# A change to a kernel

A Trainium2 kernel in raw Bass. Each change is traced through the code before it is run; then its result is given, and at the end why.

## The inputs

From the reference program:

~~~python
kernel_name = 'mk_conv_seq_d2_conv_nhwc768_r4_cd877f'
~~~

The reference program's inputs, by name, type and shape:

~~~text
x: float32 [8, 16, 16, 192]
L0_conv_qkv_w: float32 [192, 576]
L0_conv_qkv_b: float32 [576]
L0_conv_proj_w: float32 [192, 192]
L0_conv_proj_b: float32 [192]
L0_conv_rel_pos_h: float32 [27, 16]
L0_conv_rel_pos_w: float32 [27, 16]
L0_conv_norm1_w: float32 [192]
L0_conv_norm1_b: float32 [192]
L0_conv_norm2_w: float32 [192]
L0_conv_norm2_b: float32 [192]
L0_conv_fc1_w: float32 [192, 768]
L0_conv_fc1_b: float32 [768]
L0_conv_fc2_w: float32 [768, 192]
L0_conv_fc2_b: float32 [192]
L1_conv_wq: float32 [192, 576]
L1_conv_bq: float32 [576]
L1_conv_wk: float32 [192, 576]
L1_conv_bk: float32 [576]
L1_conv_wv: float32 [192, 576]
L1_conv_bv: float32 [576]
L1_conv_rel_pos_0: float32 [31, 48]
L1_conv_rel_pos_1: float32 [31, 48]
L1_conv_wo: float32 [576, 192]
L1_conv_bo: float32 [192]
L1_conv_ln1_scale: float32 [192]
L1_conv_ln1_offset: float32 [192]
L1_conv_ln2_scale: float32 [192]
L1_conv_ln2_offset: float32 [192]
L1_conv_w1: float32 [192, 768]
L1_conv_b1: float32 [768]
L1_conv_w2: float32 [768, 192]
L1_conv_b2: float32 [192]
~~~

## The kernel

This version passes the check below. Parts that the changes do not touch are left out, as marked.

~~~python
from contextlib import ExitStack
import numpy as np
import concourse.bass as bass
from concourse import mybir
F32 = mybir.dt.float32
F32R = mybir.dt.float32r
ALU = mybir.AluOpType
ACT = mybir.ActivationFunctionType
AX = mybir.AxisListType
P = 128
B, H, W, C = 8, 16, 16, 192
T = H * W
NT = T // P
CH = C // 2
# ... lines 15 to 17 left out
HEADS = 12
WS = 14
D0 = C // HEADS
D1 = 48
GH0 = CH // D0
NPAIR = HEADS // 2
N0 = WS * WS
HT0 = N0 // 2
NREM = T - N0
EDGE = H - WS
RPAD = 64
K0ROWS = D0 + 2 * WS
KR0ROWS = K0ROWS + 3
K1REL = D1
K1ROWS = K1REL + 2 * H
NEG = -1.0e30
L0_UNITS = [("main", 4 * q + j) if s == 0 else ("rem", 2 * q + j)
            for q in range(3) for s, j in ((0, 0), (0, 1), (1, 0), (0, 2), (0, 3), (1, 1))]
class Img:
    def __init__(self, pair, par):
        self.pair, self.par = pair, par
    def at(self, per, k):
        return self.pair * (2 * per) + (self.par * per + k)
    def counts(self, per, k):
        value = self.at(per, k)
# ... lines 43 to 48 stand in the diff
    def next(self):
        return Img(self.pair, self.par + 1)
    def prev(self):
        return Img(self.pair, self.par - 1)
def image_loop(eng, step):
    step(Img(0, 0), False, True)
    step(Img(0, 1), True, True)
    with eng.Fori(1, B // 2 - 1) as pair:
        step(Img(pair, 0), True, True)
        step(Img(pair, 1), True, True)
# ... lines 59 to 62 left out
def mlp_loop(eng, step):
    step(Img(0, 0), True, True)
    step(Img(0, 1), True, True)
    with eng.Fori(1, B // 2 - 1) as pair:
        step(Img(pair, 0), True, True)
        step(Img(pair, 1), True, True)
    step(Img(B // 2 - 1, 0), True, False)
    step(Img(B // 2 - 1, 1), False, False)
def build(nc, a, out):
    with ExitStack() as ctx:
        def sb(name, shape, dt=F32):
            return ctx.enter_context(nc.sbuf_tensor(name, shape, dt))
        def lent(name, shape):
            with nc.sbuf_tensor(name, shape, F32) as buffer:
                return buffer
        def whole_and_low(name, shape):
            return lent(name, shape), sb(name + "_low", shape, F32R)
        def sem(name):
            return ctx.enter_context(nc.semaphore(name))
        bank = [ctx.enter_context(nc.psum_tensor(f"bank{i}", [P, 512], F32)) for i in range(8)]
        S_BANK, PT_BANK, O_BANK, G_BANK = bank[0:3], bank[3:5], bank[5], bank[6:8]
        Y_BANK = O_BANK
        x_all = sb("x_all", [P, B * NT, C])
# ... lines 86 to 92 stand in the diff
        early = lent("early", [P, sum(early_sizes.values())])
        late_shapes = {"fc1_0": (CH, 2, MLP), "fc1_1": (CH, 2, MLP),
                       "wq1": (CH, 2, HEADS * D1), "wk1": (CH, 2, HEADS * D1), "wv1": (CH, 2, HEADS * D1)}
        high = {name: sb(f"{name}_high", list(shape), F32R) for name, shape in late_shapes.items()}
        relw1 = [sb("relw_h1", [CH, H, 2, H]), sb("relw_w1", [CH, W, 2, W])]
        sb("early_rest", [P, sum(early_sizes.values()) - sum(s_[1] * s_[2] for s_ in late_shapes.values()) - 2 * H * 2 * H])
        def carve(rows, name, *shape):
            at = sum(list(early_sizes.values())[:list(early_sizes).index(name)])
            view = early[0:rows, at:at + early_sizes[name]]
            letters = "abc"[:len(shape)]
            return view.rearrange(f"p ({' '.join(letters)}) -> p {' '.join(letters)}", **dict(zip(letters, shape)))
# ... lines 104 to 107 left out
        wq1, wq1_low = whole_and_low("wq1", [CH, 2, HEADS * D1])
        wk1, wk1_low = whole_and_low("wk1", [CH, 2, HEADS * D1])
        wv1, wv1_low = whole_and_low("wv1", [CH, 2, HEADS * D1])
        wo1 = sb("wo1", [P, NPAIR, C])
# ... lines 112 to 115 left out
        kpad0 = sb("kpad0", [D0, HEADS])
        qb1 = sb("qb1", [CH, NPAIR])
        kb1 = sb("kb1", [CH, NPAIR])
        fc1b = [sb(f"fc1b{l}", [P, NM]) for l in range(2)]
        vb0 = sb("vb0", [P, 3])
        vb1 = sb("vb1", [P, NPAIR])
# ... lines 122 to 127 left out
        blk0 = sb("blk0", [CH, GH0])
        blk1 = sb("blk1", [CH, 2])
        relw = [carve(CH, "relw_h0", WS, GH0, WS), carve(CH, "relw_w0", WS, GH0, WS)] + relw1
# ... lines 131 to 136 left out
        lnst = sb("lnst", [P, NT, 6])
        lnag = sb("lnag", [P, NT, 2])
        lnve = sb("lnve", [P, NT])
        lnrs = sb("lnrs", [P, NT])
        mhalf = sb("mhalf", [P, NT])
        xhat = sb("xhat", [P, NT, C])
        xnT, xnL = whole_and_low("xnT", [CH, 2, T])
# ... lines 144 to 157 stand in the diff
        VR0 = [carve(NREM, f"VR0_{i}", HEADS, 32) for i in range(2)]
        area = sb("area", [P, 2 * NT * HEADS * 64 + (8 + NPAIR) * T])
        PTm0 = area[0:HT0, 0:HEADS * 2 * N0].rearrange("p (h k q) -> p h k q", h=HEADS, k=2)
        hT = [area[:, i * NM * T:(i + 1) * NM * T].rearrange("p (m t) -> p m t", m=NM) for i in range(2)]
        V1 = [area[:, i * 1536:(i + 1) * 1536].rearrange("p (t h d) -> p t h d", t=NT, h=HEADS) for i in range(2)]
        PT1 = area[:, 3072:3072 + 8 * T].rearrange("p (b k q) -> p b k q", b=4, k=2)
        AO1 = area[:, 3072 + 8 * T:3072 + (8 + NPAIR) * T].rearrange("p (q t) -> p q t", q=NPAIR)
        PTr0 = area[0:NREM, HEADS * 2 * N0:HEADS * 2 * N0 + NPAIR * P].rearrange("p (h q) -> p h q", h=NPAIR)
        AO0 = area[:, HEADS * 2 * N0 + NPAIR * P:HEADS * 2 * N0 + NPAIR * P + 3 * T].rearrange("p (q t) -> p q t", q=3)
        relnat = []
        for i, (n, rep, d) in enumerate(((27, GH0, D0), (27, GH0, D0), (31, 2, D1), (31, 2, D1))):
            relnat.append(area[0:n, (16 + i) * P:(16 + i) * P + rep * d].rearrange("r (h d) -> r h d", d=d))
        nmax = sb("nmax", [P, 3, 2])
        esum = sb("esum", [P, 3, 2])
# ... lines 172 to 177 stand in the diff
        ld_w = sem("ld_w")
        ld_later = sem("ld_later")
        ld_zeroed = sem("ld_zeroed")
        ld_odd = sem("ld_odd")
        ld_const = sem("ld_const")
# ... lines 183 to 190 stand in the diff
        prep_pool = sem("prep_pool")
        relw_h0_done = sem("relw_h0_done")
        relw_w0_done = sem("relw_w0_done")
# ... lines 194 to 199 left out
        xdone = [sem(f"xdone{i}") for i in range(4)]
# ... lines 201 to 206 left out
        def table_loads(i, name):
            r_, rep, d = relnat[i].shape
            return [(relnat[i], a[name].unsqueeze(1).broadcast_to([r_, rep, d]))]
# ... lines 210 to 214 left out
        first += [(qb0[:], col(qkvb, 2)), (kb0[:], col(qkvb, 2, C)),
                  (kpad0[:], qkvb[C:2 * C].rearrange("(h d) -> d h", d=D0))]
# ... lines 217 to 219 left out
        later = [(fc1w[0][:], a["L0_conv_fc1_w"].rearrange("(c p) n -> p c n", p=CH)),
# ... lines 221 to 226 left out
                 (qb1[:], col(a["L1_conv_bq"], NPAIR)), (kb1[:], col(a["L1_conv_bk"], NPAIR)),
# ... lines 228 to 233 left out
        for j in range(4):
            late.append((wproj0[32 * j:32 * j + D0, :, :],
                         a["L0_conv_proj_w"].rearrange("(q j d) n -> j d q n", j=4, d=D0)[j]))
            late.append((vb0[32 * j:32 * j + D0, :], qkvb[2 * C:].rearrange("(q j d) -> j d q", j=4, d=D0)[j]))
        for j in range(2):
            late.append((wo1[64 * j:64 * j + D1, :, :],
                         a["L1_conv_wo"].rearrange("(q j d) n -> j d q n", j=2, d=D1)[j]))
# ... lines 241 to 249 stand in the diff
        landed = {e: sem(f"landed_{e}") for e in ("pe", "dve", "pool", "sp")}
        def land(eng, name):
            eng.sem_inc(landed[name], 1)
        class Norm:
# ... lines 254 to 259 left out
            def dve_stats(self, eng, n):
                s, v = self.x_before(n)
                eng.wait_ge(s, v)
                for t in range(NT):
                    nc.vector.bn_stats(lnst[:, t, :], self.x(n, t)).then_inc(self.stats, 1)
                eng.wait_ge(self.stats, n.at(2 * NT, NT))
                land(eng, "dve")
                for t in range(NT):
                    nc.vector.bn_aggr(lnag[:, t, :], lnst[:, t, :]).then_inc(self.stats, 1)
            def x(self, n, t):
                return x_all[:, bass.ds(n.at(NT, t), 1), :].rearrange("p a c -> p (a c)")
            def pool_rstd(self, eng, n):
                eng.wait_ge(self.stats, n.at(2 * NT, 2 * NT))
                land(eng, "pool")
# ... lines 274 to 276 left out
            def dve_xhat(self, eng, n, transposed, per, k):
# ... lines 278 to 280 left out
                for t in range(NT):
                    nc.vector.tensor_scalar(xhat[:, t, :], self.x(n, t), lnag[:, t, 0:1], lnrs[:, t:t + 1],
                                            ALU.subtract, ALU.mult).then_inc(self.xhat, 1)
        class Mlp:
# ... lines 285 to 307 left out
            def pe_norm(self, eng, n):
                for c in range(2):
                    if n.counts(2, 0):
                        eng.wait_ge(self.xn[c], n.at(2, 0))
                    for t in range(NT):
                        eng.wait_ge(self.norm.xhat, n.at(NT, t + 1))
# ... lines 314 to 396 left out
            def run(self, eng, which, between=None, following=None):
# ... lines 398 to 442 left out
                def step(n, has_next, has_second):
                    {"pe": pe_step, "act": act_step, "dve": dve_step}[which](n, has_next, has_second)
                    if between and isinstance(n.pair, int):
                        between(eng, n)
                mlp_loop(eng, step)
            def run_pool(self, eng, between=None, following=None):
                self.norm.pool_rstd(eng, Img(0, 1))
                def step(n, has_next, has_second):
# ... lines 451 to 455 left out
                    if between and isinstance(n.pair, int):
                        between(eng, n)
                mlp_loop(eng, step)
        class Attention:
            def __init__(self, l, x_before, done, units, pv_after):
                self.l, self.done, self.units = l, done, units
                self.norm = Norm(2 * l, x_before)
                self.NU = len(units)
                self.pv_after = pv_after
                tiles = [len(self.tiles(u)) for u in range(self.NU)]
                self.cum = [sum(tiles[:u]) for u in range(self.NU + 1)]
                self.NTL = self.cum[-1]
                self.pt_cum = [[sum(self.pt_engine(v) == e for v in range(u)) for u in range(self.NU + 1)]
                               for e in range(2)]
                s = f"a{l}_"
                self.s_rdy = sem(s + "scores")
# ... lines 472 to 480 left out
                self.xb = sem(s + "xbias")
                self.g_rdy = [sem(s + "g0"), sem(s + "g1")]
# ... lines 483 to 493 stand in the diff
            def dve_max(self, eng, n, u):
                eng.wait_ge(self.s_rdy, n.at(self.NU, u + 1))
                sc = self.score_tiles(u)
                nc.vector.tensor_reduce(nmax[0:sc.shape[0], u % 3, 0:sc.shape[1]], sc, AX.X, ALU.max,
                                        negate=True).then_inc(self.m_rdy, 1)
            def act_exp(self, eng, n, u):
                eng.wait_ge(self.m_rdy, n.at(self.NU, u + 1))
                if n.counts(self.NU, u - 2):
                    eng.wait_ge(self.t_rdy, n.at(self.NU, u - 2))
                sc = self.score_tiles(u)
                rows, k, cols = sc.shape
                for t in range(k):
                    nc.scalar.activation(Pb[u % 3][0:rows, t, 0:cols], sc[:, t, :], ACT.Exp,
                                         bias=nmax[0:rows, u % 3, t:t + 1],
                                         accum_out=esum[0:rows, u % 3, t:t + 1]).then_inc(self.e_rdy, 1)
            def dve_norm(self, eng, n, u):
                rows, _, keep = self.tiles(u)[0]
                k = len(self.tiles(u))
                eng.wait_ge(self.e_rdy, n.at(self.NTL, self.cum[u + 1]))
                nc.vector.reciprocal(rsum[0:rows, u % 3, 0:k], esum[0:rows, u % 3, 0:k]).then_inc(self.r_rdy, 1)
                eng.wait_ge(self.r_rdy, n.at(self.NU, u + 1))
                for t in range(k):
                    nc.vector.tensor_scalar(Pb[u % 3][0:rows, t, 0:keep], Pb[u % 3][0:rows, t, 0:keep],
                                            rsum[0:rows, u % 3, t:t + 1], None, ALU.mult).then_inc(self.p_rdy, 1)
            def pe_probsT(self, eng, n, u):
                eng.wait_ge(self.p_rdy, n.at(self.NTL, self.cum[u + 1]))
                m, v = (n, u - 2) if u >= 2 else (n.prev(), self.NU + u - 2)
# ... lines 521 to 523 left out
                if len(self.tiles(u)) == 1:
                    land(eng, "pe")
                self.emit_probsT(eng, n, u).then_inc(self.t_rdy, 1)
            def pt_out(self, eng, n, u, copy):
                eng.wait_ge(self.t_rdy, n.at(self.NU, u + 1))
# ... lines 529 to 535 left out
            def pe_transpose_x(self, eng, n):
                for c in range(2):
                    self.g_free(eng, n, c, 0)
                    for t in range(NT):
                        eng.wait_ge(self.norm.xhat, n.at(NT, t + 1))
# ... lines 541 to 550 left out
            def dve_xn(self, eng, n):
# ... lines 552 to 555 left out
                nc.vector.tensor_scalar(xnT[:, 1, :], G_BANK[1][0:CH, 0:T], lnw[2 * self.l][:, 1:2],
# ... lines 557 to 564 left out
            def pool_xbias(self, eng, n):
# ... lines 566 to 569 left out
                if isinstance(n.pair, int) and n.pair == 0:
                    eng.wait_ge(obias_done, 2)
                nc.gpsimd.tensor_tensor(xbias[:], x_all[:, bass.ds(n.at(NT, 0), NT), :],
                                        obias[self.l][:].unsqueeze(1).broadcast_to([P, NT, C]),
                                        ALU.add).then_inc(self.xb, 1)
            def dve_back(self, eng, n):
                eng.wait_ge(self.y, n.at(1, 1))
                eng.wait_ge(self.xb, n.at(1, 1))
                nc.vector.tensor_tensor(x_all[:, bass.ds(n.at(NT, 0), NT), :],
                                        Y_BANK[:, 0:NT * C].rearrange("p (t c) -> p t c", t=NT), xbias[:],
                                        ALU.add).then_inc(self.done, 1)
            def run(self, eng, which, meanwhile=None, between={}, started=False, before_v=None, following=None):
# ... lines 582 to 589 left out
                        f(eng, Img(0, 0))
                    if k in between:
                        between[k](eng)
# ... lines 593 to 600 stand in the diff
                else:
                    for u in range(3):
                        self.dve_max(eng, Img(0, 0), u)
                    self.dve_norm(eng, Img(0, 0), 0)
                def step(n, has_prev, has_next):
                    def ahead(u, k):
                        if u + k < self.NU:
                            return n, u + k
                        return (n.next(), u + k - self.NU) if has_next else None
                    for u in range(self.NU):
                        slot(eng, n, u, has_prev, ahead)
# ... lines 612 to 630 left out
            def groups_at(self, n, u, has_prev):
                behind = u - self.VALUES_BEHIND
                if behind < 0:
# ... lines 634 to 642 stand in the diff
                    self.pe_values(eng, m, g)
                if u == self.VALUES_BEHIND and has_prev:
                    self.pe_back(eng, n.prev())
            def act_slot(self, eng, n, u, has_prev, ahead):
                if ahead(u, 2):
                    self.act_exp(eng, *ahead(u, 2))
                if self.pt_engine(u) == 0:
                    self.pt_out(eng, n, u, nc.scalar.copy)
                if u == 2 and ahead(self.NU - 1, 1):
# ... lines 652 to 654 left out
            def dve_slot(self, eng, n, u, has_prev, ahead):
                if ahead(u, 1):
                    self.dve_norm(eng, *ahead(u, 1))
                if self.pt_engine(u) == 1:
                    self.pt_out(eng, n, u, nc.vector.tensor_copy)
                if ahead(u, 3):
                    self.dve_max(eng, *ahead(u, 3))
                for m, g in self.groups_at(n, u, has_prev):
                    self.dve_ao(eng, m, g)
                if u == 1 and ahead(self.NU - 1, 1):
# ... lines 665 to 685 left out
        class Attention0(Attention):
            G_USES = (6, 5)
            G_OUTS = (6, 5)
            V_SLOT = 10
# ... lines 690 to 695 stand in the diff
                kind, h = self.units[u]
                p = n.parity
                if u == 0:
# ... lines 699 to 716 stand in the diff
                if kind == "main":
                    for kc in range(2):
                        for t in range(2):
                            mm = nc.tensor.transpose(ptb[0:HT0, kc * T + t * P:kc * T + (t + 1) * P],
                                                     pb[:, t, kc * HT0:(kc + 1) * HT0], ident[:])
                    return mm
                return nc.tensor.transpose(ptb[0:NREM, 0:P], pb[:, 0, 0:NREM], ident[:])
            def pt_views(self, u):
                kind, h = self.units[u]
                if kind == "main":
                    return (PTm0[:, h, :, :].rearrange("p k (r c) -> p k r c", c=WS),
                            PT_BANK[u % 2][0:HT0, :].rearrange("p (k r c) -> p k r c", k=2, c=W)[:, :, 0:WS, 0:WS])
                return PTr0[:, h, :], PT_BANK[u % 2][0:NREM, 0:P]
            def pt_free(self, u):
                return 3, u // 6 - 2
            def pe_values(self, eng, n, q):
# ... lines 733 to 741 left out
                for kc in range(2):
                    for j in range(4):
                        nc.tensor.matmul(O_BANK[32 * j:32 * j + 32, 0:N0], V0[p][:, kc, 4 * q + j, :],
                                         PTm0[:, 4 * q + j, kc, :], start=(kc == 0), stop=(kc == 1))
                for j in range(4):
                    mm = nc.tensor.matmul(O_BANK[32 * j:32 * j + 32, N0:T], VR0[p][:, 4 * q + j, :],
                                          PTr0[:, 2 * q + j // 2, RPAD * (j % 2):RPAD * (j % 2) + NREM],
                                          start=True, stop=True)
                mm.then_inc(self.pv, 1)
            def ao_view(self, q):
                return AO0[:, q, :].rearrange("p (r c) -> p r c", c=W)
            def act_ao(self, eng, n, q):
# ... lines 754 to 757 left out
                e = EDGE * WS
                parts = ((ao[:, 0:WS, WS:W], N0, e), (ao[:, WS:H, 0:WS], N0 + e, e),
# ... lines 760 to 763 left out
            def dve_ao(self, eng, n, q):
# ... lines 765 to 768 left out
                nc.vector.tensor_copy(self.ao_view(q)[:, 0:WS, 0:WS],
                                      O_BANK[:, 0:N0].rearrange("p (r c) -> p r c", c=WS)).then_inc(self.ao[1], 1)
# ... lines 771 to 807 left out
            def act_q(self, eng, n, g):
                eng.wait_ge(self.g_rdy[0], n.at(6, 2 + g))
                if g == 0:
                    if n.counts(16 * 2 * GH0, 0):
                        eng.wait_ge(self.scat, n.at(16 * 2 * GH0, 0))
# ... lines 813 to 816 left out
            def dve_k(self, eng, n, g):
                eng.wait_ge(self.g_rdy[1], n.at(5, 2 + g))
                if g == 0:
                    if n.counts(16 * 2 * GH0, 0):
                        eng.wait_ge(self.scat, n.at(16 * 2 * GH0, 0))
                nc.vector.tensor_scalar(self.kd[:, g, :], G_BANK[1][0:CH, 0:T], kb0[:, g:g + 1], D0 ** -0.5,
                                        ALU.add, ALU.mult).then_inc(self.g_out[1], 1)
            def pe_v(self, eng, n):
# ... lines 825 to 832 left out
                eng.wait_ge(self.xgath, n.at(3, 3))
# ... lines 834 to 837 left out
            def act_v(self, eng, n):
# ... lines 839 to 841 left out
                nc.scalar.copy(V0[n.parity][:, 0, :, 0:D0], G_BANK[0][0:HT0, 0:C].rearrange("p (h d) -> p h d", d=D0))\
                  .then_inc(self.g_out[0], 1)
                eng.wait_ge(self.g_rdy[0], n.at(6, 6))
                nc.scalar.copy(VR0[n.parity][:, :, 0:D0], G_BANK[0][0:NREM, 0:C].rearrange("p (h d) -> p h d", d=D0))\
                  .then_inc(self.g_out[0], 1)
            def dve_v(self, eng, n):
# ... lines 848 to 850 left out
                nc.vector.tensor_copy(V0[n.parity][:, 1, :, 0:D0],
                                      G_BANK[1][0:HT0, 0:C].rearrange("p (h d) -> p h d", d=D0))\
                  .then_inc(self.g_out[1], 1)
            def pe_rel(self, eng, n, b):
                eng.wait_ge(self.g_out[0], n.at(6, 3))
                if isinstance(n.pair, int) and n.pair == 0:
                    eng.wait_ge(relw_h0_done, WS)
                    eng.wait_ge(relw_w0_done, WS)
                self.g_free(eng, n, b, 3)
                lines = G_BANK[b][0:GH0 * WS, :].rearrange("p (i x) -> p i x", i=H)
                qv = self.qd[:, :, :].rearrange("k g (r c) -> k r g c" if b else "k g (r c) -> k c g r", c=W)
                for i in range(WS):
                    mm = nc.tensor.matmul(lines[:, i:H:WS, :], relw[1 - b][:, i, :, :].rearrange("k h w -> k (h w)"),
                                          qv[:, i:H:WS, :, :], start=True, stop=True)
                mm.then_inc(self.g_rdy[b], 1)
            def dve_rel(self, eng, n):
                eng.wait_ge(self.g_rdy[1], n.at(5, 4))
                if n.counts(16 * 2 * GH0, 0):
                    eng.wait_ge(self.relscat, n.at(16 * 2 * GH0, 0))
                m = GH0 * WS
                nc.vector.tensor_copy(self.reld[0].rearrange("p g (r c) -> p g r c", c=W),
                                      G_BANK[1][0:m, :].rearrange("p (r g c) -> p g r c", g=2, c=W)).then_inc(self.g_out[1], 1)
            def act_rel(self, eng, n):
                eng.wait_ge(self.g_rdy[0], n.at(6, 4))
                if n.counts(16 * 2 * GH0, 0):
                    eng.wait_ge(self.relscat, n.at(16 * 2 * GH0, 0))
                m = GH0 * WS
                nc.scalar.copy(self.reld[1].rearrange("p g (r c) -> p g r c", c=W),
                               G_BANK[0][0:m, :].rearrange("p (c g r) -> p g r c", g=2, r=H)).then_inc(self.g_out[0], 1)
# ... lines 880 to 886 stand in the diff
                    p = n.parity
                    eng.wait_ge(self.g_out[0], n.at(6, 3))
                    land(eng, "sp")
                    eng.wait_ge(self.g_out[1], n.at(5, 3))
                    land(eng, "sp")
# ... lines 892 to 903 stand in the diff
                    land(eng, "sp")
                    self.scatter_rel(eng, p, range(GH0 // 2) if n.index0() else range(GH0))
                image(Img(0, 0))
                after_first()
                image(Img(0, 1))
                with eng.Fori(1, B // 2) as pair:
                    image(Img(pair, 0))
                    image(Img(pair, 1))
            def pool_front(self, eng, n):
                p, e = n.parity, EDGE * WS
# ... lines 914 to 916 left out
                land(eng, "pool")
                cuts = ((0, e, slice(0, WS), slice(WS, W)), (e, 2 * e, slice(WS, H), slice(0, WS)),
                        (2 * e, NREM, slice(WS, H), slice(WS, W)))
                def gather(dst, src, semaphore):
                    v = src.rearrange("p h (r c) -> p h r c", c=W)
                    for lo, hi, r, c in cuts:
                        nc.gpsimd.tensor_copy(dst[:, :, lo:hi].rearrange("p h (r c) -> p h r c", c=c.stop - c.start),
                                              v[:, :, r, c]).then_inc(semaphore, 1)
                gather(xr0[:, :, :], xnT[:, :, :], self.xgath)
                eng.wait_ge(self.scat, n.at(16 * 2 * GH0, 16 * 2 * GH0))
# ... lines 927 to 936 stand in the diff
                self.gath = sem("a0_gather")
                self.xmain = [sem("a0_xm0"), sem("a0_xm1")]
                self.xgath = sem("a0_xgather")
# ... lines 940 to 945 left out
        class Attention1(Attention):
            G_USES = (10, 10)
            G_OUTS = (11, 11)
            V_SLOT = 7
# ... lines 950 to 955 stand in the diff
                p = n.parity
                if u == 0:
                    eng.wait_ge(self.scat, n.at(64, 64))
                    eng.wait_ge(self.relscat, n.at(64, 64))
                    eng.wait_ge(self.relscat_w, n.at(64, 64))
# ... lines 961 to 967 stand in the diff
                        mm = nc.tensor.transpose(PT_BANK[u % 2][:, kc * T + t * P:kc * T + (t + 1) * P],
                                                 Pb[u % 3][:, t, kc * P:(kc + 1) * P], ident[:])
                return mm
            def pt_views(self, u):
                return PT1[:, u % 4, :, :].rearrange("p k q -> p (k q)"), PT_BANK[u % 2][:, 0:2 * T]
            def pt_free(self, u):
                return NPAIR, u // 2 - 1
            def pe_values(self, eng, n, q):
# ... lines 976 to 980 left out
                if n.counts(NPAIR, q):
                    eng.wait_ge(self.ao[0], n.at(NPAIR, q))
                for kc in range(2):
                    for j in range(2):
                        mm = nc.tensor.matmul(O_BANK[64 * j:64 * j + 64, 0:T], V1[p][:, kc, 2 * q + j, :],
                                              PT1[:, (2 * q + j) % 4, kc, :], start=(kc == 0), stop=(kc == 1))
                mm.then_inc(self.pv, 1)
            def act_ao(self, eng, n, q):
                eng.wait_ge(self.pv, n.at(NPAIR, q + 1))
                if n.counts(1, 0):
                    eng.wait_ge(self.y, n.at(1, 0))
                nc.scalar.copy(AO1[:, q, :], O_BANK[:, 0:T]).then_inc(self.ao[0], 1)
            def dve_ao(self, eng, n, q):
                pass
            def pe_back(self, eng, n):
                eng.wait_ge(self.ao[0], n.at(NPAIR, NPAIR))
                if n.counts(1, 0):
                    eng.wait_ge(self.done, n.at(1, 0))
                for t in range(NT):
                    for q in range(NPAIR):
                        mm = nc.tensor.matmul(Y_BANK[:, t * C:(t + 1) * C], AO1[:, q, t * P:(t + 1) * P],
                                              wo1[:, q, :], start=(q == 0), stop=(q == NPAIR - 1))
                mm.then_inc(self.y, 1)
            def act_xn(self, eng, n):
# ... lines 1005 to 1008 left out
                for dst, done in ((xnT, self.x_whole[0]), (xnH, self.g_out[0])):
# ... lines 1010 to 1032 left out
            def act_q(self, eng, n, g):
                eng.wait_ge(self.g_rdy[0], n.at(10, 2 + g))
                if g == 0:
                    if n.counts(64, 0):
                        eng.wait_ge(self.scat, n.at(64, 0))
# ... lines 1038 to 1041 left out
            def dve_k(self, eng, n, g):
                eng.wait_ge(self.g_rdy[1], n.at(10, 2 + g))
                if g == 0:
                    if n.counts(64, 0):
                        eng.wait_ge(self.scat, n.at(64, 0))
# ... lines 1047 to 1061 left out
            def act_v(self, eng, n, t):
                eng.wait_ge(self.g_rdy[0], n.at(10, 9 + t))
                if n.counts(NPAIR, -NPAIR):
                    eng.wait_ge(self.pv, n.at(NPAIR, -NPAIR))
                nc.scalar.copy(*self.v_views(n, t, 0)).then_inc(self.g_out[0], 1)
            def dve_v(self, eng, n, t):
                eng.wait_ge(self.g_rdy[1], n.at(10, 9 + t))
                if n.counts(NPAIR, -NPAIR):
                    eng.wait_ge(self.pv, n.at(NPAIR, -NPAIR))
# ... lines 1071 to 1084 left out
            def rel_views(self, b, s):
                rows = slice(64 * s, 64 * s + 64)
                src = G_BANK[b][rows, 0:8 * 48]
                dst = self.reld[rows, :, :].rearrange("p g (r c) -> p g r c", c=W)
# ... lines 1089 to 1105 left out
            def sp(self, eng):
                def image(n):
                    p = n.parity
                    if n.counts(self.NU, -self.NU):
                        eng.wait_ge(self.s_rdy, n.at(self.NU, -self.NU))
# ... lines 1111 to 1113 left out
                    for j in range(2):
                        eng.dma_start(Q1[p][0:D1, j:HEADS:2, :], self.qd[D1 * j:D1 * (j + 1), :, :]).then_inc(self.scat, 16)
                    eng.wait_ge(self.g_out[1], n.at(11, 7))
                    land(eng, "sp")
                    for j in range(2):
                        eng.dma_start(K1[p][0:D1, j:HEADS:2, :], self.kd[D1 * j:D1 * (j + 1), :, :]).then_inc(self.scat, 16)
# ... lines 1120 to 1125 left out
                with eng.Fori(1, B // 2) as pair:
                    image(Img(pair, 0))
                    image(Img(pair, 1))
            def scatter_rel(self, eng, n, halves):
                for s in halves:
                    for j in range(2):
                        at = K1REL + H * (s // 2)
                        first = 6 * (s % 2) + j
                        eng.dma_start(Q1[n.parity][at:at + H, first:first + 5:2, :],
                                      self.reld[32 * s + H * j:32 * s + H * (j + 1), :, :])\
                           .then_inc((self.relscat, self.relscat_w)[s // 2], 16)
            def pool_front(self, eng, n):
                if n.counts(self.NU, -self.NU):
                    eng.wait_ge(self.s_rdy, n.at(self.NU, -self.NU))
                for b in range(2):
                    eng.wait_ge(self.g_out[b], n.at(11, 9))
                land(eng, "pool")
# ... lines 1143 to 1157 left out
            def setup(self):
# ... lines 1159 to 1165 left out
                self.act_fronts = {2: [self.act_xn], 3: each(self.act_q, (0, 1, 2)), 4: each(self.act_q, (3, 4)),
                                   5: each(self.act_q, (5,)), 6: [self.act_rel], 7: each(self.act_v, (0,)),
                                   8: each(self.act_v, (1,))}
# ... lines 1169 to 1175 stand in the diff
        m1 = Mlp(1, ACT.Gelu_apprx_tanh, xdone[2], xdone[3], True)
        a0.setup()
        a1.setup()
        stages = (a0, m0, a1, m1)
        def stage_start(eng, i):
            if i:
                eng.wait_ge(xdone[i - 1], B)
# ... lines 1183 to 1185 left out
        zero_pad = [QR0[i][0:K0ROWS, :, NREM:RPAD] for i in range(2)]
        zero_v = VR0 + V0
        vbc = [area[:, 0:3 * P].rearrange("p (q m) -> p q m", q=3),
               area[:, 3 * P:(3 + NPAIR) * P].rearrange("p (q m) -> p q m", q=NPAIR)]
        tab_bank = O_BANK
        relw_spec = ((WS, GH0, blk0), (WS, GH0, blk0), (H, 2, blk1), (W, 2, blk1))
        def spread(engine, i):
            win, heads, blk = relw_spec[i]
            for line in range(win):
                row = reltab[i][:, win - 1 - line:2 * win - 1 - line]
                yield engine.tensor_tensor(relw[i][:, line, :, :], row.unsqueeze(1).broadcast_to([CH, heads, win]),
                                           blk[:].unsqueeze(2).broadcast_to([CH, heads, win]), ALU.mult)
        def table_products(layer):
            for i in (2 * layer, 2 * layer + 1):
                n = reltab[i].shape[1]
                nc.tensor.matmul(tab_bank[0:CH, 32 * i:32 * i + n], relnat[i].rearrange("r h d -> r (h d)"),
                                 (flip, flip27)[layer == 0][:], start=True, stop=True).then_inc(prep_pe, 1)
        def pe_meanwhile(pe):
# ... lines 1204 to 1207 left out
            for l, (w, k) in enumerate(((wproj0, 3), (wo1, NPAIR))):
# ... lines 1209 to 1216 left out
        def dve_meanwhile(dve):
# ... lines 1218 to 1221 left out
            for l, (v, k) in enumerate(((vb0, 3), (vb1, NPAIR))):
                nc.vector.tensor_copy(vbc[l], v[:].unsqueeze(2).broadcast_to([P, k, P])).then_inc(prep_dve, 1)
            nc.vector.tensor_scalar(KP0[0:D0], kpad0[:].unsqueeze(2).broadcast_to([D0, HEADS, N0]), D0 ** -0.5, None,
# ... lines 1225 to 1231 left out
        def weights_at(n):
            return {(0, 0): 0, (0, 1): 1, (B // 2 - 1, 0): 2}.get((n.pair, n.par))
# ... lines 1234 to 1242 left out
        def dve_tables1(dve, n):
            if n.pair == 0:
                dve.wait_ge(prep_dve, 4)
                for instruction in spread(nc.vector, 2 + n.par):
                    instruction.then_inc(relw_done, 1)
        @block.sync
        def _(sp):
            sp.dma_start(x_all[:, 0:NT, :], x_view[:, 0:NT, :]).then_inc(ld_x0, 16)
            for dst, src in for_norm:
# ... lines 1252 to 1264 stand in the diff
                    sp.dma_start(dst, src).then_inc(ld_later, 16)
                sp.wait_ge(ld_odd, 16 * len(late_odd))
            a0.sp(sp, load_later)
            stage_start(sp, 1)
            for dst, src in rows1:
                sp.dma_start(dst, src).then_inc(ld_rows1, 16)
            a1.sp(sp)
            with sp.Fori(0, B) as n:
                sp.wait_ge(xdone[3], n + 1)
                sp.dma_start(out_view[:, bass.ds(n * NT, NT), :], x_all[:, bass.ds(n * NT, NT), :]).then_inc(out_done, 16)
            sp.wait_ge(out_done, 16 * B)
# ... lines 1276 to 1282 stand in the diff
                nc.gpsimd.memset(z, 0.0).then_inc(zeroed_pad, 1)
# ... lines 1284 to 1297 stand in the diff
                pool.wait_ge(ld_const, 16 * len(first_rows))
            a0.run_pool(pool, following=lambda e: m0.norm.pool_rstd(e, Img(0, 0)), before_front=tables)
            stage_start(pool, 1)
# ... lines 1301 to 1310 left out
        def _(pe):
# ... lines 1312 to 1315 left out
            a0.run(pe, "pe", pe_meanwhile, {2: tables}, following=lambda e, part: m0.start(e, "pe", a0, part))
# ... lines 1317 to 1319 left out
            pe.wait_ge(relw_done, H + W)
# ... lines 1321 to 1329 left out
        def _(act):
            for dst, src in rest:
                act.dma_start(dst, src).then_inc(ld_w, 16)
# ... lines 1333 to 1335 left out
            def scatter_first(act):
                act.wait_ge(a0.g_out[0], 4)
                act.wait_ge(a0.g_out[1], 4)
                a0.scatter_rel(act, 0, range(GH0 // 2, GH0))
                act.wait_ge(zeroed_v, 4)
            def start_mlp0(act, part):
                act.wait_ge(ld_later, 16 * len(later))
                m0.start(act, "act", a0, part)
            a0.run(act, "act", between={2: loaded, 7: scatter_first}, following=start_mlp0)
            stage_start(act, 1)
            m0.run(act, "act", act_weights1, following=lambda e, part: a1.start(e, "act", m0, part))
            a1.run(act, "act", m1.act_weights, started=True, following=lambda e, part: m1.start(e, "act", a1, part))
            stage_start(act, 3)
# ... lines 1349 to 1355 stand in the diff
                dve.wait_ge(prep_pe, 2)
                for i in (0, 1):
                    nc.vector.tensor_copy(reltab[i][:], tab_bank[0:CH, 32 * i:32 * i + 27]).then_inc(prep_dve, 1)
# ... lines 1359 to 1363 left out
            def start_mlp0(dve, part):
                dve.wait_ge(ld_later, 16 * len(later))
                m0.start(dve, "dve", a0, part)
            a0.run(dve, "dve", dve_meanwhile, {2: tables, 6: zeros_there},
# ... lines 1368 to 1373 left out
def shape_constants():
    c = {"c_ident": np.eye(P), "c_flip31": np.eye(31)[::-1], "c_flip27": np.eye(27)[::-1]}
    ch = np.arange(CH)
    c["c_blk0"] = ch[:, None] // D0 == np.arange(GH0)
    c["c_blk1"] = ch[:, None] // D1 == np.arange(2)
    t = np.arange(T)
    c["c_hot0"] = np.concatenate([np.arange(WS)[:, None] == (t // W) % WS, np.arange(WS)[:, None] == (t % W) % WS])
    c["c_hot1"] = np.concatenate([np.arange(H)[:, None] == t // W, np.arange(W)[:, None] == t % W])
    grid = t.reshape(H, W)
    parts = [grid[:WS, WS:].ravel(), grid[WS:, :WS].ravel(), grid[WS:, WS:].ravel()]
# ... lines 1384 to 1386 left out
    c["c_hotrem"] = np.concatenate([c["c_hot0"][:, rem], mask])
    c["c_qwin"] = np.concatenate([np.arange(3)[:, None] == window, np.zeros((3, RPAD - NREM))], axis=1)
    kh, kw = np.arange(N0) // WS, np.arange(N0) % WS
    pad = [kw >= EDGE, kh >= EDGE, (kh >= EDGE) | (kw >= EDGE)]
    c["c_hotpad"] = np.concatenate([np.arange(WS)[:, None] == kh, np.arange(WS)[:, None] == kw,
# ... lines 1392 to 1406 left out
~~~

## The check

Each version is built for the chip and then run in the instruction-level simulator with its race detector on. The run must end, and the outputs must be finite and agree with the reference within bounds. A version can fail by a data race, a semaphore race, a deadlock, NaN or inf, wrong values, a read of memory that it has not written, or a refusal by the build. The simulator fills memory that was never written with NaN and refuses most reads of bytes that still belong to an earlier tile. The race detector takes semaphore waits and drains, with what follows from them, as order. Queue order serves between TensorE's matmuls and transposes, except in the row-tile case below; on another engine it does not order a compute instruction's write after an earlier compute instruction's read, whatever the distance. It also counts as data races, when nothing orders them, two engines on one PSUM bank and 32-partition quadrant, reads included; two matmuls from different row tiles of one tiling mode into one bank and quadrant; and two Pool instructions in which different Q7 cores both read or both write the same 16 partitions, the cores being counted from each operand's start partition. A wait on an engine's compute instruction covers its earlier compute instructions. Most reads of SBUF or PSUM bytes last written under another tensor's name are refused, padding included.

## Change 1, to the kernel above

~~~diff
--- before.py
+++ after.py
@@ -43,6 +43,8 @@
         return not isinstance(value, int) or value > 0
     def index0(self):
         return isinstance(self.pair, int) and self.pair == 0 and self.par == 0
+    def first_pair(self):
+        return isinstance(self.pair, int) and self.pair == 0 and self.par < 2
     @property
     def parity(self):
         return self.par % 2
@@ -86,7 +88,7 @@
         x_view = a["x"].rearrange("b (t r) w c -> (r w) (b t) c", t=NT)
         out_view = out.rearrange("b (t r) w c -> (r w) (b t) c", t=NT)
         ident = sb("ident", [P, P])
-        early_sizes = {"KP0": HEADS * N0, "QR0_0": HEADS * RPAD, "QR0_1": HEADS * RPAD, "KR0_0": HEADS * NREM,
+        early_sizes = {"QR0_0": HEADS * RPAD, "QR0_1": HEADS * RPAD, "KR0_0": HEADS * NREM,
                        "KR0_1": HEADS * NREM, "V0_0": 2 * HEADS * 32, "V0_1": 2 * HEADS * 32,
                        "VR0_0": HEADS * 32, "VR0_1": HEADS * 32,
                        "relw_h0": WS * GH0 * WS, "relw_w0": WS * GH0 * WS}
@@ -144,14 +146,16 @@
         xnH = sb("xnH", [CH, 2, T], F32R)
         xns = (xnT[:], xnH[:], xnL[:])
         xbias = sb("xbias", [P, NT, C])
+        operands0 = lent("operands0", [P, 4 * NPAIR * T + HEADS * N0])
         Q1 = [sb(f"Q_{i}", [K1ROWS, HEADS, T]) for i in range(2)]
         K1 = [sb(f"K_{i}", [K1ROWS, HEADS, T]) for i in range(2)]
-        Q0, K0 = Q1, K1
+        pairs0 = [operands0[:, i * NPAIR * T:(i + 1) * NPAIR * T].rearrange("p (h t) -> p h t", h=NPAIR) for i in range(4)]
+        Q0, K0 = pairs0[0:2], pairs0[2:4]
         dense = [sb("dense_q", [CH, NPAIR, T]), sb("dense_k", [CH, NPAIR, T])]
         rel_dense = sb("rel_dense", [P, 3, T])
-        QR0 = [carve(K1ROWS, f"QR0_{i}", HEADS, RPAD) for i in range(2)]
-        KR0 = [carve(K1ROWS, f"KR0_{i}", HEADS, NREM) for i in range(2)]
-        KP0 = carve(K1ROWS, "KP0", HEADS, N0)
+        QR0 = [carve(KR0ROWS, f"QR0_{i}", HEADS, RPAD) for i in range(2)]
+        KR0 = [carve(KR0ROWS, f"KR0_{i}", HEADS, NREM) for i in range(2)]
+        KP0 = operands0[0:KR0ROWS, 4 * NPAIR * T:].rearrange("p (h t) -> p h t", h=HEADS)
         xr0 = sb("xr0", [CH, 2, NREM])
         xm0 = rel_dense[0:CH].rearrange("p g t -> p (g t)")[:, 0:2 * N0].rearrange("p (c t) -> p c t", c=2)
         V0 = [carve(HT0, f"V0_{i}", 2, HEADS, 32) for i in range(2)]
@@ -172,6 +176,7 @@
         rsum = sb("rsum", [P, 3, 2])
         Pb = [sb(f"Pb{i}", [P, 2, T]) for i in range(3)]
         ld_x0 = sem("ld_x0")
+        ld_x1 = sem("ld_x1")
         ld_x = sem("ld_x")
         ld_norm = sem("ld_norm")
         ld_first = sem("ld_first")
@@ -183,8 +188,6 @@
         zeroed = sem("zeroed")
         zeroed_pad = sem("zeroed_pad")
         zeroed_v = sem("zeroed_v")
-        zeroed_even = sem("zeroed_even")
-        zeroed_odd = sem("zeroed_odd")
         ld_rows1 = sem("ld_rows1")
         prep_pe = sem("prep_pe")
         prep_dve = sem("prep_dve")
@@ -241,9 +244,12 @@
             late.append((vb1[64 * j:64 * j + D1, :], a["L1_conv_bv"].rearrange("(q j d) -> j d q", j=2, d=D1)[j]))
         def per_head(v):
             return v.unsqueeze(1).broadcast_to([v.shape[0], HEADS, v.shape[1]])
+        def per_pair(v):
+            return v.unsqueeze(1).broadcast_to([v.shape[0], NPAIR, v.shape[1]])
         def constant_rows(i):
             return [(KR0[i][D0:KR0ROWS], per_head(a["c_hotrem"])), (QR0[i][K0ROWS:KR0ROWS], per_head(a["c_qwin"])),
-                    (K1[i][D0:K0ROWS], per_head(a["c_hot0"]))]
+                    (K0[i][D0:K0ROWS], per_pair(a["c_hot0"])),
+                    (K0[i][64 + D0:64 + K0ROWS], per_pair(a["c_hot0"]))]
         first_rows = [(KP0[D0:KR0ROWS], per_head(a["c_hotpad"]))] + constant_rows(0)
         late_odd = constant_rows(1)
         rows1 = [(K1[i][K1REL:K1ROWS], per_head(a["c_hot1"])) for i in range(2)]
@@ -483,11 +489,13 @@
                 self.g_out = [sem(s + "g0out"), sem(s + "g1out")]
                 self.scat = sem(s + "scatter")
                 self.relscat = sem(s + "relscat")
-            def pe_scores(self, eng, n, u):
-                used = self.cum[u - 2] if u >= 2 else self.cum[self.NU + u - 2] - self.NTL
+            def pe_scores(self, eng, n, u, units=1):
+                v = u + units - 1
+                used = self.cum[v - 2] if v >= 2 else self.cum[self.NU + v - 2] - self.NTL
                 if n.counts(self.NTL, used):
                     eng.wait_ge(self.e_rdy, n.at(self.NTL, used))
-                self.emit_scores(eng, n, u).then_inc(self.s_rdy, 1)
+                for mm in self.emit_scores(eng, n, u):
+                    mm.then_inc(self.s_rdy, 1)
             def score_tiles(self, u):
                 rows, cols, k = self.tiles(u)[0][0], self.tiles(u)[0][1], len(self.tiles(u))
                 return S_BANK[u % 3][0:rows, 0:k * cols].rearrange("p (t c) -> p t c", t=k)
@@ -593,8 +601,8 @@
                 if meanwhile:
                     meanwhile(eng)
                 if which == "pe":
-                    for u in range(3):
-                        self.pe_scores(eng, Img(0, 0), u)
+                    for u, units in self.first_scores:
+                        self.pe_scores(eng, Img(0, 0), u, units)
                 elif which == "act":
                     for u in range(2):
                         self.act_exp(eng, Img(0, 0), u)
@@ -634,9 +642,12 @@
                     return [(n.prev(), g) for g in self.pv_after.get(self.NU + behind, ())] if has_prev else []
                 return [(n, g) for g in self.pv_after.get(behind, ())]
             def pe_slot(self, eng, n, u, has_prev, ahead):
-                if ahead(u, 3):
+                units = self.scores_at(u + 3)
+                if units == 1 and ahead(u, 3):
                     self.pe_scores(eng, *ahead(u, 3))
                 self.pe_probsT(eng, n, u)
+                if units == 2 and ahead(u, 3):
+                    self.pe_scores(eng, *ahead(u, 3), units)
                 if u == 2 and ahead(self.NU - 1, 1):
                     self.pe_transpose_x(eng, n.next())
                 for m, g in self.groups_at(n, u, has_prev):
@@ -690,6 +701,9 @@
             VALUES_BEHIND = 1
             def pt_engine(self, u):
                 return int(self.units[u][0] == "rem" or u % 6 == 3)
+            first_scores = ((0, 2), (2, 1))
+            def scores_at(self, u):
+                return (2, 0, 1)[u % 3]
             def tiles(self, u):
                 return [(P, N0, N0)] * 2 if self.units[u][0] == "main" else [(P, NREM + N0, NREM)]
             def emit_scores(self, eng, n, u):
@@ -699,18 +713,21 @@
                     eng.wait_ge(self.scat, n.at(16 * 2 * GH0, 16 * 2 * GH0))
                     eng.wait_ge(self.relscat, n.at(16 * 2 * GH0, 16 * 2 * GH0))
                 if kind == "main":
-                    k = K0[p][:, h, :].rearrange("k (r c) -> k r c", c=W)[:, 0:WS, 0:WS]
+                    mm = [None, None]
                     for t in range(2):
-                        mm = nc.tensor.matmul(S_BANK[u % 3][:, t * N0:(t + 1) * N0],
-                                              Q0[p][:, h, t * P:(t + 1) * P], k, start=True, stop=True)
+                        for j in range(2):
+                            rows = slice(64 * j, 64 * j + K0ROWS)
+                            k = K0[p][rows, h // 2, :].rearrange("k (r c) -> k r c", c=W)[:, 0:WS, 0:WS]
+                            mm[j] = nc.tensor.matmul(S_BANK[(u + j) % 3][:, t * N0:(t + 1) * N0],
+                                                     Q0[p][rows, h // 2, t * P:(t + 1) * P], k, start=True, stop=True)
                     return mm
-                eng.wait_ge(self.gath, n.at(6, 6))
+                eng.wait_ge(self.gath, n.at(12, 12))
                 land(eng, "pe")
                 for j in range(2):
                     for keys, lo, hi in ((KR0[p], 0, NREM), (KP0, NREM, NREM + N0)):
                         mm = nc.tensor.matmul(S_BANK[u % 3][RPAD * j:RPAD * (j + 1), lo:hi],
-                                              QR0[p][0:KR0ROWS, 2 * h + j, :], keys[0:KR0ROWS, 2 * h + j, :], start=True, stop=True)
-                return mm
+                                              QR0[p][:, 2 * h + j, :], keys[:, 2 * h + j, :], start=True, stop=True)
+                return [mm]
             def emit_probsT(self, eng, n, u):
                 kind, h = self.units[u]
                 pb, ptb = Pb[u % 3], PT_BANK[u % 2]
@@ -880,7 +897,8 @@
             def scatter_rel(self, eng, p, heads):
                 for h in heads:
                     for i in range(2):
-                        eng.dma_start(Q0[p][D0 + i * WS:D0 + (i + 1) * WS, h:HEADS:GH0, :],
+                        at = 64 * (h % 2) + D0 + i * WS
+                        eng.dma_start(Q0[p][at:at + WS, h // 2:NPAIR:GH0 // 2, :],
                                       self.reld[i][h * WS:(h + 1) * WS, :, :]).then_inc(self.relscat, 16)
             def sp(self, eng, after_first):
                 def image(n):
@@ -892,12 +910,14 @@
                     if n.counts(self.NU, -self.NU):
                         eng.wait_ge(self.s_rdy, n.at(self.NU, -self.NU))
                     land(eng, "sp")
-                    if n.counts(6, -6):
-                        eng.wait_ge(self.gath, n.at(6, -6))
+                    if n.counts(12, -12):
+                        eng.wait_ge(self.gath, n.at(12, -12))
                     land(eng, "sp")
                     for h in range(GH0):
                         for src, dst in ((self.qd, Q0), (self.kd, K0)):
-                            eng.dma_start(dst[p][0:D0, h:HEADS:GH0, :], src[h * D0:(h + 1) * D0, :, :]).then_inc(self.scat, 16)
+                            at = 64 * (h % 2)
+                            eng.dma_start(dst[p][at:at + D0, h // 2:NPAIR:GH0 // 2, :],
+                                          src[h * D0:(h + 1) * D0, :, :]).then_inc(self.scat, 16)
                     eng.wait_ge(self.g_out[1], n.at(5, 4))
                     land(eng, "sp")
                     eng.wait_ge(self.g_out[0], n.at(6, 4))
@@ -927,10 +947,18 @@
                 if n.counts(self.NU, -self.NU):
                     eng.wait_ge(self.s_rdy, n.at(self.NU, -self.NU))
                 land(eng, "pool")
-                gather(KR0[p][0:D0], K0[p][0:D0], self.gath)
+                eng.wait_ge(self.xgath, n.at(3, 3))
+                land(eng, "pool")
+                for j in range(2):
+                    gather(KR0[p][0:D0, j::2, :], K0[p][64 * j:64 * j + D0], self.gath)
+                    eng.wait_ge(self.gath, n.at(12, 3 * j + 3))
+                    land(eng, "pool")
                 eng.wait_ge(self.relscat, n.at(16 * 2 * GH0, 16 * 2 * GH0))
                 land(eng, "pool")
-                gather(QR0[p][0:K0ROWS], Q0[p][0:K0ROWS], self.gath)
+                for j in range(2):
+                    gather(QR0[p][0:K0ROWS, j::2, :], Q0[p][64 * j:64 * j + K0ROWS], self.gath)
+                    eng.wait_ge(self.gath, n.at(12, 3 * j + 9))
+                    land(eng, "pool")
             def setup(self):
                 self.qd, self.kd = dense[0][:, 0:2, :], dense[1][:, 0:2, :]
                 self.reld = [dense[i][0:GH0 * WS, 2:4, :] for i in range(2)]
@@ -950,6 +978,9 @@
             VALUES_BEHIND = 1
             def pt_engine(self, u):
                 return u % 4 == 3
+            first_scores = ((0, 1), (1, 1), (2, 1))
+            def scores_at(self, u):
+                return 1
             def tiles(self, u):
                 return [(P, T, T)] * 2
             def emit_scores(self, eng, n, u):
@@ -961,7 +992,7 @@
                 for t in range(NT):
                     mm = nc.tensor.matmul(S_BANK[u % 3][:, t * T:(t + 1) * T], Q1[p][:, u, t * P:(t + 1) * P],
                                           K1[p][:, u, :], start=True, stop=True)
-                return mm
+                return [mm]
             def emit_probsT(self, eng, n, u):
                 for kc in range(2):
                     for t in range(NT):
@@ -1169,7 +1200,7 @@
                 self.dve_fronts = {0: [self.dve_stats], 1: [self.dve_xhat], 2: [self.dve_xn], 3: each(self.dve_k, (0, 1, 2)),
                                    4: each(self.dve_k, (3, 4)), 5: each(self.dve_k, (5,)), 6: [self.dve_rel],
                                    7: each(self.dve_v, (0,)), 8: each(self.dve_v, (1,))}
-        a0 = Attention0(0, lambda n: (ld_x0 if n.index0() else ld_x, 16), xdone[0], L0_UNITS, {6 * q + 5: [q] for q in range(3)})
+        a0 = Attention0(0, lambda n: (ld_x if not n.first_pair() else (ld_x0, ld_x1)[n.par], 16), xdone[0], L0_UNITS, {6 * q + 5: [q] for q in range(3)})
         m0 = Mlp(0, ACT.Gelu, xdone[0], xdone[1], False)
         a1 = Attention1(1, lambda n: (xdone[1], n.at(1, 1)), xdone[2], [("main", h) for h in range(HEADS)],
                         {2 * q + 1: [q] for q in range(NPAIR)})
@@ -1252,13 +1283,12 @@
                 sp.dma_start(dst, src).then_inc(ld_norm, 16)
             for dst, src in first:
                 sp.dma_start(dst, src).then_inc(ld_first, 16)
-            sp.dma_start(x_all[:, NT:, :], x_view[:, NT:, :]).then_inc(ld_x, 16)
+            sp.dma_start(x_all[:, NT:2 * NT, :], x_view[:, NT:2 * NT, :]).then_inc(ld_x1, 16)
             sp.wait_ge(zeroed, len(zero_weights))
-            sp.wait_ge(zeroed_even, 2)
             for dst, src in late:
                 sp.dma_start(dst, src).then_inc(ld_zeroed, 16)
             def load_later():
-                sp.wait_ge(zeroed_odd, 2)
+                sp.dma_start(x_all[:, 2 * NT:, :], x_view[:, 2 * NT:, :]).then_inc(ld_x, 16)
                 for dst, src in late_odd:
                     sp.dma_start(dst, src).then_inc(ld_odd, 16)
                 for dst, src in later:
@@ -1276,7 +1306,6 @@
         @block.gpsimd
         def _(pool):
             nc.gpsimd.memset(mhalf[:], -0.5).then_inc(prep_pool, 1)
-            nc.gpsimd.memset(Q1[0][:], 0.0).then_inc(zeroed_even, 1)
             for z in zero_weights:
                 nc.gpsimd.memset(z[:], 0.0).then_inc(zeroed, 1)
             for z in zero_pad:
@@ -1284,14 +1313,11 @@
             pool.wait_ge(prep_pool, 1)
             def tables(pool):
                 pool.wait_ge(zeroed_pad, 2)
-                pool.wait_ge(zeroed_even, 2)
                 for dst, src in first_rows:
                     pool.dma_start(dst, src).then_inc(ld_const, 16)
                 pool.wait_ge(a0.norm.xhat, NT)
                 for z in zero_v:
                     nc.gpsimd.memset(z[:], 0.0).then_inc(zeroed_v, 1)
-                for z in (K1[1], Q1[1]):
-                    nc.gpsimd.memset(z[:], 0.0).then_inc(zeroed_odd, 1)
                 pool.wait_ge(prep_dve, 2)
                 for instruction in spread(nc.gpsimd, 1):
                     instruction.then_inc(relw_w0_done, 1)
@@ -1349,7 +1375,6 @@
             m1.run(act, "act")
         @block.vector
         def _(dve):
-            nc.vector.memset(K1[0][:], 0.0).then_inc(zeroed_even, 1)
             dve.wait_ge(ld_norm, 16 * len(for_norm))
             def tables(dve):
                 dve.wait_ge(ld_first, 16 * len(first))
~~~

### Trace

1. Hunks in order.
- `first_pair()` is added to `Img`.
- "KP0" leaves `early_sizes`, so every carved offset drops by 2352 elements.
- `operands0` is lent ahead of `Q_0`, `Q_1`, `K_0`, `K_1`. `Q0`, `K0` and `KP0` become its views, and `QR0`/`KR0` get 47 rows.
- `ld_x1` is added; `zeroed_even` and `zeroed_odd` go.
- `constant_rows` gets two `K0` loads at partitions 16 and 80.
- `pe_scores` takes `units`, and `first_scores` and `scores_at` drive it.
- Layer 0 main scores become two row groups into two banks.
- Scatters go to `64 * (h % 2)`. The `gath` count goes from 6 to 12, with added Pool waits.
- The x load is split in three, and the Q1/K1 memsets and their waits are removed.

2. Space. `operands0` has 4·6·256 + 12·196 = 8496 elements. The four tensors allocated over it have 3072 each, 12288 in all, so it adds nothing. The new early sum is 1536+1440+1536+768+2352 = 7632. The late tensors hold 4·MLP + 3456, and `relw1` holds 1024. The MLP line is left out; with 4·192 = 768 the rest is 7632−6528−1024 = 80, still positive. The printed lines show no refusal.

3. Do the shifted early bytes get a new overlap hazard? `fc1_0_high` at 0..1536 used to lie on `KP0` and now lies on `QR0_0` and `QR0_1`. The last reader of `KP0` was the last rem matmul of image 7, and that same matmul reads `QR0_1`. Whatever order the write of `fc1_0_high` obeys (its lines are left out) covers the same instruction. `wq1_high` at 3072 now lies on `V0`, read last by the pv matmuls. ACT passes `stage_start(act, 1)`, `xdone[0] >= 8`, before `act_weights1`. `relw1` at 6528..7552 lies on `relw_w0`, and DVE has finished `dve_back` of image 7 before any m0 step.

4. Does layer 1 read stale names? It reads Q1 and K1 over all 80 rows. Q1 rows 0:48 come from `scat`, and 48:80 from the two rel scatters (rows 48:64 and 64:80, each for heads 0..5 and 6..11). K1 rows 0:48 come from `scat`, and 48:80 from `rows1`. All are written under the new names, and SP issues them after `xdone[0] >= B`, but for Q1 rows 64:80, which Pool issues after `xdone[1] >= B`. The removed memsets leave no unwritten row.

5. Does layer 0 read unwritten rows now? Main scores take rows 0:44 and 64:108. For h=5, `at` = 64 and the pairs are `2:6:3` = 2 and 5, which are heads 5 and 11. For h=0 the pairs are 0 and 3, heads 0 and 6. Rows 0:16 come from `scat`, 16:44 from `scatter_rel`, both at plus 64 for odd heads. K0 rows 16:44 and 80:108 are the constant loads. `QR0` rows 0:44 are gathered for 60 columns, columns 60:64 come from `zero_pad`, and rows 44:47 from `c_qwin`. Every row has a writer.

6. Are the K0 constants ordered? Parity 0 loads sit in `first_rows`, counted by `len(first_rows)`. The PE-side wait is in left-out lines, and it was already needed for `K1[0]`. Parity 1: SP waits `ld_odd, 16 * len(late_odd)` before scattering image 1, and PE waits on `scat`.

7. Row tiles. K=44 at partition 0 and K=44 at 64 are two 64-row tiles. For u%3 = 0, j=0 goes to bank 0 and j=1 to bank 1; units 3,4 give banks 0,1 again, and so do 15,16. Rem units, 2, 5, ... 17, use bank 2 from partition 0. No layer 0 bank sees two row tiles from the scores. The starts at 0 and 64 match the Trainium skill's tensor engine page.

8. Increments: `mm[0]` (t=1, j=0) raises `s_rdy` first, then `mm[1]`. Could they arrive swapped across row tiles? The skill's tensor engine page states that concurrent matmuls complete in program order. Each bank's last matmul carries its own increment, so `dve_max` for u waits on the right one.

9. Bank reuse: u=3, units=2 gives v=4 and `used` = cum[2], meaning exps 0 and 1 have finished. These are the last readers of banks 0 and 1. At u=0 of image 1, v=1 gives cum[17] of image 0, so exp 16 is done. For image 0 the value is negative and the wait is skipped.

10. Does the pairing hang? The prologue scores 0,1 then 2. Slot 0 transposes 0, then scores 3,4, needing exp 1 from ACT's prologue. Slot 1 scores nothing. Slot 2 scores 5, needing exp 2 from ACT slot 0. Slot 3 transposes 3, then scores 6,7, needing exp 4 at the head of ACT slot 2. Exp 4 needs max 4 in DVE slot 1 and probsT(1), both earlier. Slot 15 scores units 0,1 of the next image, and slot 17 scores unit 2. On the last image `ahead` is None. Every need traced here points to an earlier slot or to an earlier step of the same slot, and DVE slot 3's max 6 follows PE's transpose 3, which needs norm 3 from DVE slot 2 and the copy of unit 1 from ACT slot 1.

11. Pool. The `xr0` gather reads partitions 64-79 with core 4, while the new j=1 gather reads `K0[64:80]` with core 0. The new `eng.wait_ge(self.xgath, n.at(3, 3))` separates them, and by coverage also the older 128-partition Pool work. Waits at 12n+3, +6, +9, +12 fence each gather group, including the 44-row reads at 64..107 from later Pool work. Each group is three increments, so the counts match PE's 12 and SP's −12. Partition starts 0 and 64 are ordinary, and the operands are SBUF with four dims.

12. Overwrites: SP waits `s_rdy` for image n−2 and `gath` n.at(12,−12) before scattering over Q0/K0. The s_rdy total includes both row tiles' increments.

13. x loads. Images 0 and 1 use `ld_x0` and `ld_x1`. `Img(0,1).next()` has par 2, so `first_pair` is false and it takes `ld_x`. Loop images have a register pair and take `ld_x`. SP issues the bulk load after scattering image 0, which needs only image 0's fronts. DVE needs it only for image 2, so no cycle forms. `pool_rstd` follows the DVE stats, which orders Pool's x reads.

14. Removed waits: `zeroed_even` and `zeroed_odd` guarded only the removed memsets. `zeroed_pad` and `zeroed_v` remain.

15. Weighing. No printed line yields a fault. The riskiest new access is the Pool read of partitions 64-107 by low-numbered cores, closed by the `xgath` and `gath` waits. Next is the two-row-tile score pair, closed by `S_BANK[(u + j) % 3]`. What remains is the left-out start of the MLP and the PE-side constant wait. The forecast is a pass.

Verdict before the run: it passes the check (chance of passing: 82 in 100).

### Result

The version passed the check. It also gave the right result on a Trainium2 chip.

## Why change 1 passed

A near version failed with a data race:

~~~text
RaceCondition: Serialization hazard (Pool instruction with Q7 core 4 reading SBUF partitions 64-79 then Pool instruction with Q7 core 0 reading SBUF partitions 64-79): the earlier instruction is Pool instruction #40 and engine Pool is only synchronized with Pool instructions through #14 when the current instruction issues; two Q7 cores both reading, or both writing, the same 16 SBUF partitions at the same time can corrupt data and hang the Pool engine (seen on trn2 hardware). Make the Pool engine wait for the earlier instruction's completion before it issues the current one.
Earlier instruction:
[cut]
~~~

From that version to this one:

~~~diff
--- before.py
+++ after.py
@@ -948,10 +948,16 @@
                     eng.wait_ge(self.s_rdy, n.at(self.NU, -self.NU))
                 land(eng, "pool")
+                eng.wait_ge(self.xgath, n.at(3, 3))
+                land(eng, "pool")
                 for j in range(2):
                     gather(KR0[p][0:D0, j::2, :], K0[p][64 * j:64 * j + D0], self.gath)
+                    eng.wait_ge(self.gath, n.at(12, 3 * j + 3))
+                    land(eng, "pool")
                 eng.wait_ge(self.relscat, n.at(16 * 2 * GH0, 16 * 2 * GH0))
                 land(eng, "pool")
                 for j in range(2):
                     gather(QR0[p][0:K0ROWS, j::2, :], Q0[p][64 * j:64 * j + K0ROWS], self.gath)
+                    eng.wait_ge(self.gath, n.at(12, 3 * j + 9))
+                    land(eng, "pool")
             def setup(self):
                 self.qd, self.kd = dense[0][:, 0:2, :], dense[1][:, 0:2, :]
~~~

The easiest place to break is Pool's layer 0 gather. Odd heads now sit at partition 64, so `K0[64 * j:64 * j + D0]` with j=1 is read by Q7 core 0 on partitions 64-79. The earlier `gather(xr0[:, :, :], xnT[:, :, :], self.xgath)` starts at partition 0 and spans 96 partitions, so core 4 reads 64-79.

The near version lacked the Pool waits. Its message reports a core 4 read and then a core 0 read of those partitions, with Pool synchronized only through #14 while the earlier instruction is #40. That pair is likely the `xr0` gather and the j=1 `KR0` gather; the message does not name the buffers.

The rule comes from the message: two Q7 cores may not both read, or both write, the same 16 partitions unless Pool waits for the earlier instruction. The GPSIMD page agrees that Pool program order is no barrier between cores.

Here `eng.wait_ge(self.xgath, n.at(3, 3))` closes that pair. Waits on `gath` at offsets 3, 6, 9 and 12 fence the four gather groups, including the 44-row reads at 64. Each group makes three increments, which matches `n.at(12, 12)` on PE and `n.at(12, -12)` on SP. The paired scores put their two row tiles in different banks through `S_BANK[(u + j) % 3]`.

The trace in hindsight. The forecast was right. Step 11 decided it: it named core 4 against core 0 on 64-79 and closed the pair with the `xgath` wait; the near run reports the same cores and partitions. Its counts 3, 6, 9 and 12 recompute.

Step 13 is false in "DVE needs it only for image 2": `x_all[:, 2 * NT:, :]` holds images 2 to 7, all of which take `ld_x`. Image 2 is merely the first, so its no-cycle argument stands.

Step 2 guessed MLP = 768, and step 3's fc1 and `wq1_high` ranges rest on it. Step 3 also leaned on the left-out lines that write `fc1_0_high`, and step 6 on a left-out PE wait. The pass settles these doubts for the outcome, not the guessed value itself.

To carry over. When a change moves a Pool operand to another start partition, recount which Q7 core touches each 16 partitions and look for a Pool wait or an explicit drain that covers every earlier Pool instruction in which another core reads, or writes, the same ones.
